# A change to a kernel

A Trainium2 kernel in Tile for eight cores. Each change is traced through the code before it is run; then its result is given, and at the end why.

## The inputs

From the reference program:

~~~python
kernel_name = 'mk_metaformer_d1_conv_nhwc256_r4_6ef7ac'
~~~

The reference program's inputs, by name, type and shape, before any split over the cores:

~~~text
x: bfloat16 [4, 48, 48, 64]
L0_conv_W_qkv: bfloat16 [64, 192]
L0_conv_b_qkv: bfloat16 [192]
L0_conv_W_proj: bfloat16 [64, 64]
L0_conv_b_proj: bfloat16 [64]
L0_ffn_router_w: bfloat16 [8, 64]
L0_ffn_w1: bfloat16 [8, 682, 64]
L0_ffn_w2: bfloat16 [8, 64, 682]
L0_ffn_w3: bfloat16 [8, 682, 64]
~~~

## The kernel

This version passes the check below.

~~~python
import numpy as np
import ml_dtypes
import concourse.bass as bass
from concourse import mybir
F32 = mybir.dt.float32
BF = mybir.dt.bfloat16
F16 = mybir.dt.float16
U16 = mybir.dt.uint16
U32 = mybir.dt.uint32
ALU = mybir.AluOpType
ACT = mybir.ActivationFunctionType
AX = mybir.AxisListType
CAP = 168
HT = 114
NE = 8
CH = (2, 0, 1)
SCALE = 8 ** -0.5
def input_shard_spec():
    return {"x": (("core_a", "core_b"), None, None, None)}
def _consts():
    p = np.arange(128)
    inv = 1.0 / 10000.0 ** (np.arange(2) / 2.0)
    n = np.arange(64)
    d = p % 8
    pos = np.where(d[:, None] < 4, (n // 8)[None, :], (n % 8)[None, :])
    ang = pos * inv[d % 2][:, None]
    f = np.zeros((128, 0), np.float32)
    cols = {}
    def add(store, name, a):
        cols[name] = (store["w"], a.shape[1])
        store["a"].append(a)
        store["w"] += a.shape[1]
    fs = {"a": [], "w": 0}
    add(fs, "cos", np.cos(ang).astype(np.float32))
    add(fs, "sin", np.sin(ang).astype(np.float32))
    h = (p % 64) // 8
    add(fs, "hmask", (h[:, None] == np.arange(8)[None, :]).astype(np.float32))
    add(fs, "eoff", np.tile(CAP * np.arange(8, dtype=np.float32)[None, :], (128, 1)))
    add(fs, "io8", np.tile(1.0 * np.arange(8, dtype=np.float32)[None, :], (128, 1)))
    add(fs, "qmask", (p[:, None] // 16 == np.arange(8)[None, :]).astype(np.float32))
    add(fs, "mhalf", np.full((128, 4), -0.5, np.float32))
    add(fs, "identf", np.eye(128, dtype=np.float32)[:, 0:9])
    bs = {"a": [], "w": 0}
    add(bs, "ident", np.eye(128))
    add(bs, "tri", 1.0 * (p[:, None] < p[None, :]))
    reg = np.where(n // 8 < 4, 0, np.where(n // 8 < 6, 1, 2))
    oh = (np.arange(3)[:, None] == reg[None, :]) * 1.0
    r1 = np.zeros((8, 128))
    r1[:3] = np.tile(oh, (1, 2))
    r2 = np.zeros((8, 512))
    r2[:3] = np.tile(-1e30 * (1 - oh), (1, 8))
    ss = {"a": [], "w": 0}
    add(ss, "noh", -np.kron(np.eye(8), np.ones((1, 64))))
    add(ss, "reg1", r1)
    add(ss, "reg2", r2)
    sa = np.concatenate(ss["a"], 1).astype(ml_dtypes.bfloat16)
    fa = np.concatenate(fs["a"], 1).astype(np.float32)
    ba = np.concatenate(bs["a"], 1).astype(ml_dtypes.bfloat16)
    io = (p[:, None] % 16 == p[None, :] % 16).astype(np.float16)
    return fa, ba, sa, io, cols
def kernel(tc, ins, outs):
    nc = tc.nc
    out = outs[0]
    fa, ba, sa, io, cols = _consts()
    sa_d = nc.inline_tensor(sa, "const_small")
    fa_d = nc.inline_tensor(fa, "const_f32")
    ba_d = nc.inline_tensor(ba, "const_bf16")
    io_d = nc.inline_tensor(io, "const_f16")
    import contextlib
    with contextlib.ExitStack() as es:
        cst = es.enter_context(tc.sbuf_pool(name="cst", bufs=1))
        wk = es.enter_context(tc.sbuf_pool(name="wk", bufs=1))
        ps = es.enter_context(tc.psum_pool(name="ps", bufs=1))
        V, A, G, T = nc.vector, nc.scalar, nc.gpsimd, nc.tensor
        SL = NE * CAP
        x = ins["x"]
        pid = nc.sync.partition_id()
        hh = pid % 2
        xf = x[0].rearrange("h w c -> (h w) c").rearrange("(t a p) c -> a p t c", a=2, p=128)
        xa = cst.tile([128, 9, 64], BF, name="xa")
        nc.sync.dma_start(out=xa[:, 6:9, :], in_=xf[bass.ds(hh, 1), :, 6:9, :].squeeze(0))
        nc.sync.dma_start(out=xa[:, 0:6, :], in_=xf[bass.ds(hh, 1), :, 0:6, :].squeeze(0))
        ba_s = cst.tile([128, ba.shape[1]], BF, name="ba_s")
        A.dma_start(out=ba_s[:], in_=ba_d[:, :])
        fa_s = cst.tile([128, fa.shape[1]], F32, name="fa_s")
        A.dma_start(out=fa_s[:], in_=fa_d[:, :])
        sa_s = cst.tile([8, sa.shape[1]], BF, name="sa_s")
        A.dma_start(out=sa_s[:], in_=sa_d[:, :])
        ones = cst.tile([128, 128], BF, name="ones")
        V.memset(ones[:], 1.0)
        def cf(name):
            o, w = cols[name]
            return fa_s[:, o:o + w]
        def cb(name):
            o, w = cols[name]
            return ba_s[:, o:o + w]
        def cs(name, r):
            o, w = cols[name]
            return sa_s[0:r, o:o + w]
        wqkv = cst.tile([65, 192], BF, name="wqkv")
        G.dma_start(out=wqkv[0:64, :], in_=ins["L0_conv_W_qkv"][:, :])
        G.dma_start(out=wqkv[64:65, :], in_=ins["L0_conv_b_qkv"][:].unsqueeze(0))
        wp = cst.tile([65, 64], BF, name="wp")
        G.dma_start(out=wp[0:64, :], in_=ins["L0_conv_W_proj"][:, :])
        G.dma_start(out=wp[64:65, :], in_=ins["L0_conv_b_proj"][:].unsqueeze(0))
        rw = cst.tile([8, 64], BF, name="rw")
        G.dma_start(out=rw[:], in_=ins["L0_ffn_router_w"][:, :])
        io_s = cst.tile([128, 128], F16, name="io_s")
        G.dma_start(out=io_s[:], in_=io_d[:, :])
        xr2 = x[0].rearrange("(r a) w c -> a r (w c)", a=2)
        xres = cst.tile([128, 3, 3, 64], BF, name="xres")
        for i in CH:
            r0 = 8 * i + 2
            segs = [(0, 8, r0)] if i < 2 else [(0, 6, r0), (6, 8, 0)]
            for (a, b, r) in segs:
                nc.sync.dma_start(
                    out=xres[16 * a:16 * b, i].rearrange("p s c -> p (s c)"),
                    in_=xr2[bass.ds(hh, 1), r:r + b - a, :].squeeze(0).rearrange("r (k d) -> r k d", k=16))
        wT, wtail = [], []
        for nm in ("L0_ffn_w1", "L0_ffn_w3"):
            t = cst.tile([128, 1, 2736], BF, name=f"T{nm}")
            u = cst.tile([128, 1, 16], BF, name=f"U{nm}")
            wf = ins[nm][:, :, :].rearrange("e h c -> (e h c)").rearrange("(r k) -> r k", k=128)
            V.memset(t[:, 0, 2728:2736], 0.0)
            nc.sync.dma_start_transpose(out=t[:, :, 0:2720], in_=wf[0:2720, :])
            nc.sync.dma_start_transpose(out=u[:], in_=wf[2712:2728, :])
            wT.append(t)
            wtail.append(u)
        w2n = cst.tile([128, 4, 684], BF, name="w2n")
        V.memset(w2n[:, :, 682:684], 0.0)
        nc.sync.dma_start(out=w2n[:, :, 0:682], in_=ins["L0_ffn_w2"][:, :, :].rearrange("e c h -> (e c) h").rearrange("(g p) h -> p g h", p=128))
        w2T = cst.tile([HT, 6, NE, 2, 64], BF, name="w2T")
        zz = cst.tile([96, SL // 96 * 128], BF, name="zz")
        G.memset(zz[:], 0.0)
        xd, xg = [], []
        for c in range(3):
            t = tc.dram_tile([SL, 128], BF, name=f"xd{c}")
            nc.sync.dma_start(out=t[:, :].rearrange("(p a) c -> p (a c)", p=96), in_=zz[:])
            xd.append(t)
            xg.append(cst.tile([128, 1, SL], BF, name=f"xg{c}"))
        def prep_w(g):
            for hf in range(2):
                tp = ps.tile([HT, 3, 128], BF, name="w2tp", tag="m0")
                for k in range(3):
                    o = 2 * HT * k + hf
                    T.transpose(tp[:, k, :], w2n[:, g, o:o + 2 * HT - 1:2], cb("ident"))
                A.copy(w2T[:, 3 * hf:3 * hf + 3, 2 * g:2 * g + 2], tp[:].rearrange("p q (e c) -> p q e c", e=2).unsqueeze(3).to_broadcast([HT, 3, 2, 2, 64]))
        wr = cst.tile([65, 128], BF, name="wr")
        wv4 = wqkv[:, 0:128].rearrange("p (a b c) -> p a b c", b=2, c=2)
        wr4 = wr[:, :].rearrange("p (a b c) -> p a b c", b=2, c=2)
        V.tensor_scalar(wr4[:, :, 0, :], wv4[:, :, 1, :], -1.0, None, ALU.mult)
        V.tensor_copy(wr4[:, :, 1, :], wv4[:, :, 0, :])
        rwx = cst.tile([9, 64], F32, name="rwx")
        rsum = cst.tile([8, 1], F32, name="rsum")
        rwT = cst.tile([64, 9], F32, name="rwT")
        rhi = cst.tile([65, 9], BF, name="rhi")
        rlo = cst.tile([65, 9], BF, name="rlo")
        wpT = cst.tile([64, 65], F32, name="wpT")
        m2f = cst.tile([65, 9], F32, name="m2f")
        mhi = cst.tile([65, 9], BF, name="mhi")
        mlo = cst.tile([65, 9], BF, name="mlo")
        def prep_router():
            V.memset(rwx[:], 1.0 / 64.0)
            V.tensor_reduce(rsum[:], rw[:], AX.X, ALU.add)
            V.tensor_scalar(rsum[:], rsum[:], -1.0 / 64.0, None, ALU.mult)
            V.tensor_scalar(rwx[0:8, :], rw[:], rsum[:], None, ALU.add)
            rt_ps = ps.tile([64, 9], F32, name="rt_ps", tag="w0")
            T.transpose(rt_ps[:], rwx[:], cf("identf")[0:9, 0:9])
            V.tensor_copy(rwT[:], rt_ps[:])
            V.tensor_copy(rhi[0:64], rwT[:])
            V.tensor_tensor(rlo[0:64], rwT[:], rhi[0:64], ALU.subtract)
            V.memset(rhi[64:65], 0.0)
            V.memset(rlo[64:65], 0.0)
            wpt_ps = ps.tile([64, 66], BF, name="wpt_ps", tag="w1")
            T.transpose(wpt_ps[:, 0:65], wp[:], cb("ident")[0:65, 0:65])
            V.tensor_copy(wpT[:], wpt_ps[:, 0:65])
            m2_ps = ps.tile([65, 9], F32, name="m2_ps", tag="w0")
            T.matmul(m2_ps[:], lhsT=wpT[:], rhs=rwT[:], start=True, stop=True)
            V.tensor_copy(m2f[:], m2_ps[:])
            V.tensor_copy(mhi[:], m2f[:])
            V.tensor_tensor(mlo[:], m2f[:], mhi[:], ALU.subtract)
        xnT, V2, QKbd, atw = [], [], [], []
        for c in range(3):
            t = cst.tile([65, 384], BF, name=f"xnT{c}")
            (G if c else V).memset(t[64:65, :], 1.0)
            xnT.append(t)
            t = cst.tile([128, 3, 2, 4, 2, 9], BF, name=f"V2{c}")
            G.memset(t[:], 0.0)
            V.memset(t[0:64, :, :, :, 0, 8:9], 1.0)
            V.memset(t[64:128, :, :, :, 1, 8:9], 1.0)
            V2.append(t)
            t = cst.tile([128, 3, 128], BF, name=f"QKbd{c}")
            V.memset(t[0:64, :, 64:128], 0.0)
            V.memset(t[64:128, :, 0:64], 0.0)
            QKbd.append(t)
            t = cst.tile([65, 384], BF, name=f"atw{c}")
            (G if c else V).memset(t[64:65, :], 1.0)
            atw.append(t)
        yT = cst.tile([128, 3, NE, CAP], BF, name="yT")
        x2a = cst.tile([128, 3, 3, 64], F32, name="x2a")
        gat = cst.tile([128, 3, 2, 3], F32, name="gat")
        grw = cst.tile([128, 3, 2, 3], F32, name="grw")
        Ma = cst.tile([128, 3, 3, 8], BF, name="Ma")
        oha = cst.tile([128, 3, 2, 3, 8], F32, name="oha")
        xnda = cst.tile([128, 3, 3, 2, 64], BF, name="xnda")
        wid = cst.tile([128, 3, 24], U16, name="wid")
        mhalf = cf("mhalf")
        last_exp = []
        cnt = [0]
        def rsqrt(ci, dst, ssq, eps):
            v = wk.tile([128, 3], F32, name=f"rsv{ci}")
            V.tensor_scalar(v[:], ssq, 1.0 / 64.0, eps, ALU.mult, ALU.add)
            with tc.high_priority():
                G.tensor_tensor(dst, v[:], mhalf[:, 0:3], ALU.pow)
        def chunk(ci):
            i = CH[ci]
            nt = lambda shape, dt, name: wk.tile(shape, dt, name=f"{name}{ci}")
            pt = lambda shape, dt, name, tag: ps.tile(shape, dt, name=name, tag=f"{tag}{ci}")
            xt = xa[:, 3 * i:3 * i + 3, :]
            s = nt([128, 3], F32, "ln_s")
            V.tensor_reduce(s[:], xt, AX.X, ALU.add)
            xc = nt([128, 3, 64], F32, "ln_xc")
            V.scalar_tensor_tensor(xc[:], s[:].unsqueeze(2).to_broadcast([128, 3, 64]), -1.0 / 64.0, xt, ALU.mult, ALU.add)
            sq = nt([128, 3, 64], F32, "ln_sq")
            V.tensor_tensor(sq[:], xc[:], xc[:], ALU.mult)
            ssq = nt([128, 3], F32, "ln_ssq")
            V.tensor_reduce(ssq[:], sq[:], AX.X, ALU.add)
            rs = nt([128, 3], F32, "ln_rs")
            rsqrt(ci, rs[:], ssq[:], 1e-6)
            xn = nt([128, 3, 64], BF, "xn")
            V.tensor_tensor(xn[:], xc[:], rs[:].unsqueeze(2).to_broadcast([128, 3, 64]), ALU.mult)
            yield
            tp = pt([64, 384], BF, "tp", "m")
            for j in range(3):
                T.transpose(tp[:, 128 * j:128 * j + 128], xn[:, j, :], cb("ident"))
            XT = xnT[ci]
            A.copy(XT[0:64, :], tp[:])
            XT3 = XT[:].rearrange("p (j t) -> p j t", j=3)
            t1 = nt([128, 6, 64], BF, "rope1")
            t2 = nt([128, 6, 64], BF, "rope2")
            rot = nt([128, 6, 64], BF, "rot")
            for (w, dst, tab, tg) in ((wqkv, t1, "cos", "m"), (wr, t2, "sin", "m")):
                qk = pt([128, 2, 192], F32, "qk", tg)
                for a in range(2):
                    for g in range(2):
                        T.matmul(qk[64 * g:64 * g + 64, a, :], lhsT=w[:, 64 * a:64 * a + 64],
                                 rhs=XT3[:, :, 64 * g:64 * g + 64], start=True, stop=True)
                V.tensor_tensor(dst[:], qk[:].rearrange("p a (j n) -> p (a j) n", j=3), cf(tab).unsqueeze(1).to_broadcast([128, 6, 64]), ALU.mult)
            V.tensor_tensor(rot[:], t1[:], t2[:], ALU.add)
            yield
            bd = QKbd[ci]
            for g in range(2):
                G.tensor_copy(bd[64 * g:64 * g + 64, :, 64 * g:64 * g + 64], rot[64 * g:64 * g + 64, 0:3])
            ex = nt([128, 3, 8, 64], BF, "qkex")
            hm = cf("hmask")
            for h in (7, 0, 1, 2, 6, 3, 4, 5):
                if h >= 6:
                    A.activation(ex[:, :, h, :], rot[:, 3:6], ACT.Copy, scale=hm[:, h:h + 1])
                else:
                    V.tensor_scalar(ex[:, :, h, :], rot[:, 3:6], hm[:, h:h + 1], None, ALU.mult)
            vp = pt([128, 3, 2, 4, 8], F32, "vp", "m")
            wv = wqkv[:, 128:192].rearrange("p (a b d) -> p b a d", b=2, d=8)
            for j in range(3):
                for a in range(2):
                    for b in range(2):
                        T.matmul(vp[64 * b:64 * b + 64, j, a], lhsT=XT3[:, j, 64 * a:64 * a + 64], rhs=wv[:, b], start=True, stop=True)
            v2 = V2[ci]
            for b in range(2):
                A.copy(v2[64 * b:64 * b + 64, :, :, :, b, 0:8].rearrange("p j a h d -> p (j a) h d"), vp[64 * b:64 * b + 64].rearrange("p j a h d -> p (j a) h d"))
            xrp = pt([64, 384], BF, "xrp", "m")
            for q in range(3):
                T.transpose(xrp[:, 128 * q:128 * q + 128], xres[:, i, q, :], cb("ident"))
            xrT = nt([65, 384], BF, "xrT")
            G.memset(xrT[64:65, :], 0.0)
            A.copy(xrT[0:64, :], xrp[:])
            yield
            pv = pt([128, 3, 4, 2, 2, 9], F32, "pv", "m")
            at = nt([128, 3, 4, 2, 8], BF, "at")
            msk = (i == 2)
            for j in range(3):
                S = ps.tile([128, 512], F32, name="S", tag=("w0" if j == 1 else f"s{ci}"))
                cnt[0] += 1
                T.matmul(S[:], lhsT=bd[:, j, :], rhs=ex[:, j].rearrange("p h n -> p (h n)"), start=True, stop=not msk)
                if msk:
                    T.matmul(S[:], lhsT=cs("reg1", 3), rhs=cs("reg2", 3), start=False, stop=True)
                mx = nt([128, 8], BF, "mx")
                V.tensor_reduce(mx[:], S[:].rearrange("p (h n) -> p h n", h=8), AX.X, ALU.max)
                mt = ps.tile([8, 128], BF, name="mt", tag="w1")
                T.transpose(mt[:], mx[:], cb("ident"))
                mT = nt([8, 128], BF, "mT")
                V.tensor_copy(mT[:], mt[:])
                T.matmul(S[:], lhsT=mT[:], rhs=cs("noh", 8), start=False, stop=True, skip_group_check=True)
                Pr = nt([128, 512], BF, f"Pr{j}_")
                last_exp.append(A.activation(Pr[:], S[:], ACT.Exp, scale=SCALE))
                PT = nt([128, 4, 128], BF, f"PT{j}_")
                nc.sync.dma_start_transpose(out=PT[:], in_=Pr[:])
                yield
                for h in range(4):
                    T.matmul(pv[:, j, h].rearrange("p a b d -> p a (b d)"), lhsT=PT[:, h, :], rhs=v2[:, j, :, h].rearrange("p a b d -> p a (b d)"), start=True, stop=True)
            rec = nt([128, 12, 2, 2], F32, "rec")
            pv5 = pv[:].rearrange("p j h a b d -> p (j h) a b d")
            V.reciprocal(rec[:], pv5[:, :, :, :, 8])
            for a in range(2):
                V.tensor_tensor(at[64 * a:64 * a + 64].rearrange("p j h b d -> p (j h) b d"), pv5[64 * a:64 * a + 64, :, a, :, 0:8],
                                rec[64 * a:64 * a + 64, :, a].unsqueeze(3).to_broadcast([64, 12, 2, 8]), ALU.mult)
            atp = pt([64, 3, 2, 64], BF, "atp", "m")
            for j in range(3):
                T.transpose(atp[:, j].rearrange("p g n -> p (g n)"), at[:, j].rearrange("p h b d -> p (h b d)"), cb("ident"))
            AW = atw[ci][0:64, :].rearrange("p (s w) -> p s w", s=8)
            for j in range(3):
                src = atp[:, j].rearrange("p g (s u) -> p g s u", s=8)
                for (u0, u1) in ([(0, 8)] if j < 2 else [(0, 6), (6, 8)]):
                    w0 = (16 * j + 4 + 2 * u0) % 48
                    dst = AW[:, :, w0:w0 + 2 * (u1 - u0)].rearrange("p s (u g) -> p g s u", g=2)
                    A.copy(dst, src[:, :, :, u0:u1])
            yield
            A3 = atw[ci][:].rearrange("p (t s) -> p t s", s=3)
            raw = pt([128, 3, 9], F32, "raw", "m")
            for q in range(3):
                xs = xrT[:, 128 * q:128 * q + 128]
                T.matmul(raw[:, q, :], lhsT=xs, rhs=rhi[:], start=True, stop=False)
                T.matmul(raw[:, q, :], lhsT=xs, rhs=rlo[:], start=False, stop=False)
                T.matmul(raw[:, q, :], lhsT=A3[:, :, q], rhs=mhi[:], start=False, stop=False)
                T.matmul(raw[:, q, :], lhsT=A3[:, :, q], rhs=mlo[:], start=False, stop=True)
            raws = nt([128, 3, 9], F32, "raws")
            V.tensor_copy(raws[:], raw[:])
            pr = pt([128, 3, 64], F32, "pr", "m")
            for q in range(3):
                T.matmul(pr[:, q, :], lhsT=A3[:, :, q], rhs=wp[:], start=True, stop=True)
            x2 = x2a[:, ci]
            V.tensor_tensor(x2, pr[:], xres[:, i], ALU.add)
            xc = nt([128, 3, 64], F32, "ln_xc")
            V.tensor_tensor(xc[:], x2, raws[:, :, 8:9].to_broadcast([128, 3, 64]), ALU.subtract)
            sq = nt([128, 3, 64], F32, "ln_sq")
            A.activation(sq[:], xc[:], ACT.Square)
            ssq = nt([128, 3], F32, "ln_ssq")
            V.tensor_reduce(ssq[:], sq[:], AX.X, ALU.add)
            rs = nt([128, 3], F32, "ln_rs")
            rsqrt(ci, rs[:], ssq[:], 1e-5)
            yield
            B8 = [128, 3, 8]
            t8 = nt([128, 3, 8], F32, "t8")
            e8 = nt([128, 3, 8], U32, "e8")
            for q in range(3):
                V.max(t8[:, q, :], raws[:, q, 0:8])
            for q in range(3):
                V.max_index(e8[:, q, :], t8[:, q, :], raws[:, q, 0:8])
            ef = nt([128, 2, 3], F32, "ef")
            V.tensor_copy(ef[:], e8[:, :, 0:2].rearrange("p q k -> p k q"))
            oh = oha[:, ci]
            V.tensor_tensor(oh.rearrange("p k q e -> p (k q) e"), ef[:].rearrange("p k q -> p (k q)").unsqueeze(2).to_broadcast([128, 6, 8]),
                            cf("io8").unsqueeze(1).to_broadcast([128, 6, 8]), ALU.is_equal)
            M = Ma[:, ci]
            V.tensor_tensor(M, oh[:, 0], oh[:, 1], ALU.add)
            rk = pt([128, 3, 8], F32, "rk", "m")
            for q in range(3):
                T.matmul(rk[:, q, :], lhsT=cb("tri"), rhs=M[:, q, :], start=True, stop=(q == 0))
                for qp in range(q):
                    T.matmul(rk[:, q, :], lhsT=ones[:], rhs=M[:, qp, :], start=False, stop=(qp == q - 1))
            xnd = xnda[:, ci]
            V.tensor_tensor(xnd[:, :, 0, :], xc[:], rs[:].unsqueeze(2).to_broadcast([128, 3, 64]), ALU.mult)
            A.copy(xnd[:, :, 1, :], xnd[:, :, 0, :])
            B28 = [128, 2, 3, 8]
            rks = nt([128, 3, 8], F32, "rks")
            inv = nt([128, 3, 8], F32, "inv")
            V.tensor_scalar(inv[:], rk[:], float(CAP), 65536.0, ALU.is_ge, ALU.mult)
            V.tensor_tensor(rks[:], rk[:], cf("eoff").unsqueeze(1).to_broadcast(B8), ALU.add)
            V.tensor_tensor(rks[:], rks[:], inv[:], ALU.add)
            tt = nt(B28, F32, "tt")
            idr = nt([128, 2, 3], F32, "idr")
            V.tensor_tensor(tt[:], oh, rks[:].unsqueeze(1).to_broadcast(B28), ALU.mult)
            V.tensor_reduce(idr[:], tt[:], AX.X, ALU.add)
            iu = nt([128, 2, 3], U32, "iu")
            V.tensor_copy(iu[:], idr[:])
            scs = []
            for q in range(3):
                for k in range(2):
                    sc = G.indirect_dma_start(xd[ci][:, :], bass.IndirectOffsetOnAxis(ap=iu[:, k, q:q + 1], axis=0),
                                              xnd[:, q].rearrange("p a c -> p (a c)"), None, oob_is_err=False)
                    for o in scs:
                        tc.declare_no_dep(sc.ins, o.ins, reason="disjoint rows")
                    scs.append(sc)
            xt_i = nc.sync.dma_start_transpose(out=xg[ci][:], in_=xd[ci][:, :])
            for o in scs:
                tc.add_manual_dep(xt_i.ins, o.ins.name, mybir.DependencyInfo(mybir.DependencyClass.Sync, mybir.DependencyReason.DATA), reason="gather after all scatters")
            yield
            d9 = nt([128, 3, 9], F32, "d9")
            V.tensor_tensor(d9[:, :, 0:8], raws[:, :, 0:8], t8[:, :, 0:1].to_broadcast(B8), ALU.subtract)
            V.tensor_tensor(d9[:, :, 8], t8[:, :, 1], t8[:, :, 0], ALU.subtract)
            V.tensor_tensor(d9[:], d9[:], rs[:].unsqueeze(2).to_broadcast([128, 3, 9]), ALU.mult)
            th = nt([128, 3, 9], F32, "th")
            A.activation(th[:], d9[:], ACT.Tanh, scale=0.5)
            z = nt([128, 3, 9], F32, "z")
            V.tensor_scalar(z[:], th[:], -1.0, 1.0, ALU.mult, ALU.add)
            V.reciprocal(z[:], z[:])
            V.scalar_tensor_tensor(z[:], th[:], 1.0, z[:], ALU.add, ALU.mult)
            Z = nt([128, 3], F32, "Z")
            V.tensor_reduce(Z[:], z[:, :, 0:8], AX.X, ALU.add)
            den = nt([128, 3], F32, "den")
            V.scalar_tensor_tensor(den[:], Z[:], 1e-9, z[:, :, 8], ALU.mult, ALU.add)
            V.tensor_scalar(den[:], den[:], 1.0, None, ALU.add)
            gt = grw[:, ci]
            V.reciprocal(gt[:, 0, :], den[:])
            V.tensor_tensor(gt[:, 1, :], gt[:, 0, :], z[:, :, 8], ALU.mult)
            val = nt([128, 2, 3], F32, "val")
            V.tensor_scalar(val[:], idr[:], 60000.0, None, ALU.is_lt)
            V.tensor_tensor(gat[:, ci], gt, val[:], ALU.mult)
            idx = nt([128, 2, 3], F32, "idx")
            V.tensor_scalar(idx[:], idr[:], float(SL - 1), None, ALU.min)
            D = nt([128, 6, 8], F16, "D")
            V.tensor_tensor(D[:], idx[:].rearrange("p k s -> p (k s)").unsqueeze(2).to_broadcast([128, 6, 8]), cf("qmask").unsqueeze(1).to_broadcast([128, 6, 8]), ALU.mult)
            for k in range(2):
                wps = pt([128, 24], F32, "wps", "m")
                T.matmul(wps[:], lhsT=io_s[:], rhs=D[:, 3 * k:3 * k + 3, :].rearrange("p a b -> p (a b)"), start=True, stop=True)
                V.tensor_copy(wid[64 * k:64 * k + 64, ci, :], wps[64 * k:64 * k + 64, :])
            yield
        def tails():
            for u, t in zip(wtail, wT):
                with tc.issue_after(last_exp[0].ins):
                    A.copy(t[:, 0, 2720:2728], u[:, 0, 8:16])
        HB = [("w0", "w1"), ("s0", "s1"), ("m1", "m2")]
        yps = {}
        def ffn_h(c, e, hf):
            hb = HB[(2 * (NE * c + e) + hf) % 3]
            h1 = ps.tile([HT, 3, CAP], F32, name="h1", tag=hb[0])
            h3 = ps.tile([HT, 3, CAP], F32, name="h3", tag=hb[1])
            lo = 64 * hf
            for m in range(3):
                r = 341 * e + HT * m
                for (hp, w) in ((h1, wT[0]), (h3, wT[1])):
                    T.matmul(hp[:, m, :], lhsT=w[lo:lo + 64, 0, r:r + HT], rhs=xg[c][lo:lo + 64, 0, e * CAP:(e + 1) * CAP], start=True, stop=True)
            hs_t = wk.tile([HT, 3, CAP], BF, name="hsil", bufs=4)
            hh_t = wk.tile([HT, 3, CAP], BF, name="hprod", bufs=4)
            with tc.issue_after(last_exp[-1].ins):
                A.activation(hs_t[:], h1[:], ACT.Silu)
            V.tensor_tensor(hh_t[:], hs_t[:], h3[:], ALU.mult)
            return hh_t
        def ffn_y(c, e, hts):
            if e % 3 == 0:
                yps[c] = ps.tile([128, 3, CAP], F32, name="yp", tag="m0")
            yp = yps[c]
            for q in range(6):
                T.matmul(yp[:, e % 3, :], lhsT=w2T[:, q, e].rearrange("p d c -> p (d c)"),
                         rhs=hts[q // 3][:, q % 3, :], start=(q == 0), stop=(q == 5))
            if e % 3 == 2 or e == NE - 1:
                eb = e - e % 3
                A.copy(yT[:, c, eb:e + 1, :], yp[:, 0:e + 1 - eb, :])
        obs = []
        def combine(ci):
            g = wk.tile([128, 384], BF, name="yg", bufs=2)
            G.indirect_copy(g[:], yT[:, ci].rearrange("p e c -> p (e c)"), wid[:, ci, :], True)
            pab = ps.tile([128, 3, 2, 64], F32, name="pab", tag="s2")
            o1 = wk.tile([128, 3, 64], F32, name="o1", bufs=2)
            ob = cst.tile([128, 3, 64], BF, name=f"ob{ci}")
            for q in range(3):
                T.matmul(pab[:, q].rearrange("p k c -> p (k c)"), lhsT=g[:, 128 * q:128 * q + 128], rhs=cb("ident"), start=True, stop=True)
            for q in range(3):
                V.scalar_tensor_tensor(o1[:, q, :], pab[:, q, 0], gat[:, ci, 0, q:q + 1], x2a[:, ci, q, :], ALU.mult, ALU.add)
            for q in range(3):
                V.scalar_tensor_tensor(ob[:, q, :], pab[:, q, 1], gat[:, ci, 1, q:q + 1], o1[:, q, :], ALU.mult, ALU.add)
            obs.append(ob)
        def spill_flag():
            ct = ps.tile([1, 24], F32, name="ct", tag="w0")
            for q in range(3):
                T.matmul(ct[:].rearrange("p (c e) -> p c e", c=3), lhsT=ones[:, 0:1], rhs=Ma[:, :, q, :], start=(q == 0), stop=(q == 2))
            cm = cst.tile([1, 1], F32, name="cm")
            V.tensor_reduce(cm[:], ct[:], AX.X, ALU.max)
            ci_ = cst.tile([1, 1], mybir.dt.int32, name="cmi")
            V.tensor_copy(ci_[:], cm[:])
            return ci_
        def spill_fix():
            sx = cst.tile([128, 384], BF, name="sx")
            go = cst.tile([128, 2, 3, 8], F32, name="sgo")
            dg = cst.tile([128, 2, 3], F32, name="sdg")
            with tc.For_i(0, 3) as ci:
                xnd = xnda[:, bass.ds(ci, 1)].squeeze(1)
                sp = ps.tile([128, 384], BF, name="spx", tag="w0")
                for q in range(3):
                    T.transpose(sp[:, 128 * q:128 * q + 128], xnd[:, q].rearrange("p a c -> p (a c)"), cb("ident"))
                A.copy(sx[:], sp[:])
                V.tensor_tensor(dg[:], grw[:, bass.ds(ci, 1)].squeeze(1), gat[:, bass.ds(ci, 1)].squeeze(1), ALU.subtract)
                V.tensor_tensor(go[:], oha[:, bass.ds(ci, 1)].squeeze(1), dg[:].unsqueeze(3).to_broadcast([128, 2, 3, 8]), ALU.mult)
                V.tensor_tensor(go[:, 0], go[:, 0], go[:, 1], ALU.add)
                with tc.For_i(0, NE) as e:
                    hp = []
                    wst = wk.tile([128, 2, 342], BF, name="wst")
                    for t, w in enumerate(wT):
                        V.tensor_copy(wst[:, t], w[:, 0, bass.ds(341 * e, 342)])
                    w2st = wk.tile([HT, 6, 64], BF, name="w2st")
                    V.tensor_copy(w2st[:], w2T[:, :, bass.ds(e, 1), 0, :].squeeze(2))
                    for m in range(6):
                        lo = 64 * (m // 3)
                        r = HT * (m % 3)
                        pr2 = []
                        for t, w in enumerate(wT):
                            h = ps.tile([HT, 384], F32, name=f"sh{t}", tag=HB[m % 3][t])
                            T.matmul(h[:], lhsT=wst[lo:lo + 64, t, r:r + HT], rhs=sx[lo:lo + 64, :], start=True, stop=True)
                            pr2.append(h)
                        u = wk.tile([HT, 384], BF, name="shs", bufs=2)
                        A.activation(u[:], pr2[0][:], ACT.Silu)
                        v = wk.tile([HT, 384], BF, name="shp", bufs=6)
                        V.tensor_tensor(v[:], u[:], pr2[1][:], ALU.mult)
                        hp.append(v)
                    y = ps.tile([128, 3, 64], F32, name="sy", tag="m0")
                    for q in range(3):
                        for m in range(6):
                            T.matmul(y[:, q], lhsT=hp[m][:, 128 * q:128 * q + 128], rhs=w2st[:, m], start=(m == 0), stop=(m == 5))
                    x2 = x2a[:, bass.ds(ci, 1)].squeeze(1)
                    t3 = wk.tile([128, 3, 64], F32, name="st3")
                    V.tensor_tensor(t3[:], y[:], go[:, 0, :, bass.ds(e, 1)].to_broadcast([128, 3, 64]), ALU.mult)
                    V.tensor_tensor(x2, x2, t3[:], ALU.add)
        gens = [chunk(ci) for ci in range(3)]
        NS = 12
        SK = 12
        for t in range(NS + 2 * SK):
            if t == 2 * SK:
                tails()
                for g in range(4):
                    prep_w(g)
            for ci in range(3):
                if 0 <= t - SK * ci < NS:
                    next(gens[ci], None)
            if t == 1:
                prep_router()
        seq = [(c, e) for c in range(3) for e in range(NE)]
        halves = [(c, e, hf) for (c, e) in seq for hf in range(2)]
        done = {}
        nh = 0
        cmi = spill_flag()
        over = nc.values_load(cmi[0:1, 0:1], min_val=0, max_val=384)
        state = [0]
        def ffn(ks):
            with tc.manual_schedule(engines={mybir.EngineType.PE}):
                for k in ks:
                    c, e = seq[k]
                    while state[0] < min(len(halves), 2 * k + 4):
                        h = halves[state[0]]
                        done[h] = ffn_h(*h)
                        state[0] += 1
                    ffn_y(c, e, [done[(c, e, 0)], done[(c, e, 1)]])
                    if c > 0 and e == 2:
                        combine(c - 1)
        KIF = NE
        ffn(range(KIF))
        with tc.If(over > CAP):
            spill_fix()
        ffn(range(KIF, 3 * NE))
        with tc.manual_schedule(engines={mybir.EngineType.PE}):
            combine(2)
        every = [cst.tile([128, 8, 192], BF, name=f"ev{c}") for c in range(3)]
        with tc.collective(replica_groups=[list(range(8))], shared_outs=[e[:] for e in every], sems=3) as cc:
            for c in range(3):
                cc.remote_dma_broadcast_einops(every[c][:], obs[c][:].rearrange("p s c -> p (s c)"), remote_sem=cc.sems[c], repeat="R p f -> S p R f")
            for c in range(3):
                cc.wait_inc(cc.sems[c], 16, acquire=[every[c][:]])
        q = 0
        for c in range(3):
            i = CH[c]
            for r in range(8):
                b, h_ = r // 2, r % 2
                segs = [(0, 8)] if i < 2 else [(0, 6), (6, 8)]
                for (a0, a1) in segs:
                    h0 = (16 * i + 4 + h_ + 2 * a0) % 48
                    dst = out[b, h0:h0 + 2 * (a1 - a0) - 1:2, :, :].rearrange("h w c -> h (w c)").rearrange("h (k d) -> h k d", k=16)
                    eng = nc.sync if c < 2 else (nc.sync, nc.scalar, nc.gpsimd)[q % 3]
                    q += 1
                    eng.dma_start(out=dst, in_=every[c][16 * a0:16 * a1, r, :])
~~~

## The check

Each version is built for the chip and then run in the instruction-level simulator with its race detector on. The run must end, and the outputs must be finite and agree with the reference within bounds. A version can fail by a data race, a semaphore race, a deadlock, NaN or inf, wrong values, a read of memory that it has not written, or a refusal by the build. The simulator fills memory that was never written with NaN and refuses most reads of bytes that still belong to an earlier tile. Tile gives a tile its slot at its first write; tiles of one tag take their slots in the order in which the code first writes them, while other ready work may be reordered; a deadlock over slots is found when the kernel is built.

## Change 1, to the kernel above

~~~diff
--- before.py
+++ after.py
@@ -117,15 +117,22 @@
                     out=xres[16 * a:16 * b, i].rearrange("p s c -> p (s c)"),
                     in_=xr2[bass.ds(hh, 1), r:r + b - a, :].squeeze(0).rearrange("r (k d) -> r k d", k=16))
         wT, wtail = [], []
-        for nm in ("L0_ffn_w1", "L0_ffn_w3"):
-            t = cst.tile([128, 1, 2736], BF, name=f"T{nm}")
+        WO = 16
+        for t_, nm in enumerate(("L0_ffn_w1", "L0_ffn_w3")):
+            t = cst.tile([128, 1, WO + 2736], BF, name=f"T{nm}")
             u = cst.tile([128, 1, 16], BF, name=f"U{nm}")
-            wf = ins[nm][:, :, :].rearrange("e h c -> (e h c)").rearrange("(r k) -> r k", k=128)
-            V.memset(t[:, 0, 2728:2736], 0.0)
-            nc.sync.dma_start_transpose(out=t[:, :, 0:2720], in_=wf[0:2720, :])
-            nc.sync.dma_start_transpose(out=u[:], in_=wf[2712:2728, :])
+            flat = ins[nm][:, :, :].rearrange("e h c -> (e h c)")
+            wf = flat[0:2728 * 128].rearrange("(r k) -> r k", k=128) if t_ == 0 else flat[64:64 + 2727 * 128].rearrange("(r k) -> r k", k=128)
+            last = 2728 - t_
+            V.memset(t[:, 0, WO + 2727:], 0.0)
+            nc.sync.dma_start_transpose(out=t[:, :, WO:WO + 2720], in_=wf[0:2720, :])
+            nc.sync.dma_start_transpose(out=u[:], in_=wf[last - 16:last, :])
             wT.append(t)
             wtail.append(u)
+        fl3 = ins["L0_ffn_w3"][:, :, :].rearrange("e h c -> (e h c)")
+        edge = cst.tile([128, 1], BF, name="edge")
+        G.dma_start(out=edge[64:128, :], in_=fl3[0:64].unsqueeze(1))
+        G.dma_start(out=edge[0:64, :], in_=fl3[5455 * 64:5456 * 64].unsqueeze(1))
         w2n = cst.tile([128, 4, 684], BF, name="w2n")
         V.memset(w2n[:, :, 682:684], 0.0)
         nc.sync.dma_start(out=w2n[:, :, 0:682], in_=ins["L0_ffn_w2"][:, :, :].rearrange("e c h -> (e c) h").rearrange("(g p) h -> p g h", p=128))
@@ -415,41 +422,49 @@
                 V.tensor_copy(wid[64 * k:64 * k + 64, ci, :], wps[64 * k:64 * k + 64, :])
             yield
         def tails():
-            for u, t in zip(wtail, wT):
+            for t_, (u, t) in enumerate(zip(wtail, wT)):
                 with tc.issue_after(last_exp[0].ins):
-                    A.copy(t[:, 0, 2720:2728], u[:, 0, 8:16])
+                    A.copy(t[:, 0, WO + 2720:WO + 2728 - t_], u[:, 0, 8 + t_:16])
+            with tc.issue_after(last_exp[0].ins):
+                A.copy(wT[1][64:128, 0, WO - 1:WO], edge[64:128, :])
+            with tc.issue_after(last_exp[0].ins):
+                A.copy(wT[1][0:64, 0, WO + 2727:WO + 2728], edge[0:64, :])
         HB = [("w0", "w1"), ("s0", "s1"), ("m1", "m2")]
         yps = {}
         def ffn_h(c, e, hf):
             hb = HB[(2 * (NE * c + e) + hf) % 3]
             h1 = ps.tile([HT, 3, CAP], F32, name="h1", tag=hb[0])
             h3 = ps.tile([HT, 3, CAP], F32, name="h3", tag=hb[1])
-            lo = 64 * hf
             for m in range(3):
-                r = 341 * e + HT * m
-                for (hp, w) in ((h1, wT[0]), (h3, wT[1])):
-                    T.matmul(hp[:, m, :], lhsT=w[lo:lo + 64, 0, r:r + HT], rhs=xg[c][lo:lo + 64, 0, e * CAP:(e + 1) * CAP], start=True, stop=True)
+                r = WO + 341 * e + HT * m
+                for (hp, w, p) in ((h1, wT[0], hf), (h3, wT[1], 1 - hf)):
+                    lo = 64 * p
+                    rr = r - (1 if (hp is h3 and hf == 0) else 0)
+                    T.matmul(hp[:, m, :], lhsT=w[lo:lo + 64, 0, rr:rr + HT], rhs=xg[c][lo:lo + 64, 0, e * CAP:(e + 1) * CAP], start=True, stop=True)
             hs_t = wk.tile([HT, 3, CAP], BF, name="hsil", bufs=4)
             hh_t = wk.tile([HT, 3, CAP], BF, name="hprod", bufs=4)
             with tc.issue_after(last_exp[-1].ins):
                 A.activation(hs_t[:], h1[:], ACT.Silu)
             V.tensor_tensor(hh_t[:], hs_t[:], h3[:], ALU.mult)
             return hh_t
-        def ffn_y(c, e, hts):
-            if e % 3 == 0:
-                yps[c] = ps.tile([128, 3, CAP], F32, name="yp", tag="m0")
+        def ytag():
+            cnt[0] += 1
+            return ("m0", "s2")[cnt[0] % 2]
+        def ffn_y(c, e, hf, ht):
+            if e % 3 == 0 and hf == 0:
+                yps[c] = ps.tile([128, 3, CAP], F32, name="yp", tag=ytag())
             yp = yps[c]
-            for q in range(6):
-                T.matmul(yp[:, e % 3, :], lhsT=w2T[:, q, e].rearrange("p d c -> p (d c)"),
-                         rhs=hts[q // 3][:, q % 3, :], start=(q == 0), stop=(q == 5))
-            if e % 3 == 2 or e == NE - 1:
+            for m in range(3):
+                T.matmul(yp[:, e % 3, :], lhsT=w2T[:, 3 * hf + m, e].rearrange("p d c -> p (d c)"),
+                         rhs=ht[:, m, :], start=(hf == 0 and m == 0), stop=(hf == 1 and m == 2))
+            if hf == 1 and (e % 3 == 2 or e == NE - 1):
                 eb = e - e % 3
                 A.copy(yT[:, c, eb:e + 1, :], yp[:, 0:e + 1 - eb, :])
         obs = []
         def combine(ci):
             g = wk.tile([128, 384], BF, name="yg", bufs=2)
             G.indirect_copy(g[:], yT[:, ci].rearrange("p e c -> p (e c)"), wid[:, ci, :], True)
-            pab = ps.tile([128, 3, 2, 64], F32, name="pab", tag="s2")
+            pab = ps.tile([128, 3, 2, 64], F32, name="pab", tag=ytag())
             o1 = wk.tile([128, 3, 64], F32, name="o1", bufs=2)
             ob = cst.tile([128, 3, 64], BF, name=f"ob{ci}")
             for q in range(3):
@@ -485,14 +500,15 @@
                     hp = []
                     wst = wk.tile([128, 2, 342], BF, name="wst")
                     for t, w in enumerate(wT):
-                        V.tensor_copy(wst[:, t], w[:, 0, bass.ds(341 * e, 342)])
+                        V.tensor_copy(wst[0:64, t], w[0:64, 0, bass.ds(WO + 341 * e, 342)])
+                        V.tensor_copy(wst[64:128, t], w[64:128, 0, bass.ds(WO - t + 341 * e, 342)])
                     w2st = wk.tile([HT, 6, 64], BF, name="w2st")
                     V.tensor_copy(w2st[:], w2T[:, :, bass.ds(e, 1), 0, :].squeeze(2))
                     for m in range(6):
-                        lo = 64 * (m // 3)
                         r = HT * (m % 3)
                         pr2 = []
                         for t, w in enumerate(wT):
+                            lo = 64 * ((m // 3) ^ t)
                             h = ps.tile([HT, 384], F32, name=f"sh{t}", tag=HB[m % 3][t])
                             T.matmul(h[:], lhsT=wst[lo:lo + 64, t, r:r + HT], rhs=sx[lo:lo + 64, :], start=True, stop=True)
                             pr2.append(h)
@@ -528,23 +544,22 @@
         nh = 0
         cmi = spill_flag()
         over = nc.values_load(cmi[0:1, 0:1], min_val=0, max_val=384)
-        state = [0]
-        def ffn(ks):
+        N = len(halves)
+        def ffn(n0, n1):
             with tc.manual_schedule(engines={mybir.EngineType.PE}):
-                for k in ks:
-                    c, e = seq[k]
-                    while state[0] < min(len(halves), 2 * k + 4):
-                        h = halves[state[0]]
-                        done[h] = ffn_h(*h)
-                        state[0] += 1
-                    ffn_y(c, e, [done[(c, e, 0)], done[(c, e, 1)]])
-                    if c > 0 and e == 2:
-                        combine(c - 1)
-        KIF = NE
-        ffn(range(KIF))
+                for n in range(n0, n1):
+                    if n < N:
+                        done[n] = ffn_h(*halves[n])
+                    if n >= 3:
+                        c, e, hf = halves[n - 3]
+                        ffn_y(c, e, hf, done[n - 3])
+                        if c > 0 and e == 2 and hf == 1:
+                            combine(c - 1)
+        KIF = 2 * NE + 3
+        ffn(0, KIF)
         with tc.If(over > CAP):
             spill_fix()
-        ffn(range(KIF, 3 * NE))
+        ffn(KIF, N + 3)
         with tc.manual_schedule(engines={mybir.EngineType.PE}):
             combine(2)
         every = [cst.tile([128, 8, 192], BF, name=f"ev{c}") for c in range(3)]
~~~

### Trace

1. Hunks in order.
   - Weight load: `t` grows to 2752 columns with `WO = 16`. For w3 (`t_ == 1`) the DRAM view starts 64 elements late and has 2727 rows. The zero memset moves to `WO + 2727:`. A new tile `edge` [128,1] is filled by two gpsimd DMAs.
   - `tails`: shifted column counts, and two one-column copies into `wT[1]`.
   - `ffn_h`: w1 uses partition half `hf`, w3 uses half `1 - hf`, with `rr = r - 1` for h3 at `hf == 0`.
   - `ytag`: `yp` and `pab` alternate over PSUM tags `m0` and `s2`, using the shared `cnt`.
   - `ffn_y`: called once per half, so the accumulation is split into 3 + 3 matmuls.
   - `spill_fix`: `wst` is copied in two partition halves, and `lo` depends on `t`.
   - Driver: loop over halves with lag 3, `KIF = 19`, end `N + 3 = 51`.

2. Does the shifted w3 view put each row where it is read? The flat tensor has 8*682 = 5456 rows of 64, which is 2728*128 elements. With `flat[64:64 + 2727 * 128]`, view row r holds weight row 2r+1 in elements 0..63 and row 2r+2 in 64..127. After the transpose, odd row 2s+1 is on partitions 0..63 at column WO+s. Even row 2s is on partitions 64..127 at column WO+s-1. Missing are row 0 (upper half, column WO-1 = 15) and row 5455 (lower half, column WO+2727). `edge[64:128]` takes `fl3[0:64]`, which is row 0, and `edge[0:64]` takes `fl3[5455 * 64:5456 * 64]`. Both holes are filled by the right rows.

3. Tail columns. For w1, `last = 2728`, so u holds rows 2712..2727. `u[:, 0, 8:16]` is rows 2720..2727 and goes to WO+2720..WO+2727. For w3, `last = 2727`, so u holds rows 2711..2726. `u[:, 0, 9:16]` is rows 2720..2726, seven columns into `WO + 2720:WO + 2727`. Shapes and rows match.

4. Is any column read before it is written? Columns 0..14 of both tiles, and column 15 outside the upper half of w3, are never written. The lowest reads in `ffn_h` at e=0, m=0 are w1 at 16, w3 lower half (hf=1) at 16, and w3 upper half (hf=0) at 15, which `A.copy(wT[1][64:128, 0, WO - 1:WO], ...)` wrote. The highest read is e=7, m=2: r = WO+2387+228 = WO+2615, ending at WO+2728. The memset covers WO+2727..WO+2735, so column WO+2728 is zero. w3 upper stops at WO+2727, also zero. The 342nd hidden row meets the zeroed `w2n[:, :, 682:684]`, so it adds nothing. The unwritten columns stay unread.

5. Are the new operands legal? The transpose output starts at column 16, which is 32 bytes in. The Trainium skill's DMA page asks for 32-byte SBUF alignment, a 2-byte dtype and a partition dim that is a multiple of 16; 2720 and 16 qualify, and both transposes stay on the sync queue. The DRAM offset is 128 bytes, aligned to the element. The `edge` DMAs move 64 two-byte elements to disjoint partitions, with [64,1] on both sides. SBUF growth is about 100 bytes per partition.

6. Do h1 and h3 now collide, since they use different row tiles side by side? h1 and h3 have separate tags, hence separate banks. Inside one bank all three m matmuls use one half: h1 always `hf`, h3 always `1 - hf`. The skill's PSUM page warns of two row tiles writing one bank at once. The next user of the pair is half n+3, whose parity is flipped. Its first write has to wait for the release by `A.activation(hs_t[:], h1[:], ...)` and `V.tensor_tensor(hh_t[:], hs_t[:], h3[:], ...)`, which depend on the earlier matmuls. lhsT and rhs share the same `lo`, and `xg` carries x twice because `xnd[:, :, 1, :]` copies `xnd[:, :, 0, :]`. No collision is left.

7. Can the split accumulation lose its partial sum? For e, start is at hf=0, m=0 and stop at hf=1, m=2. Between them PE runs only `ffn_h(n)`, which writes tags w0, w1, s0, s1, m1, m2. `yp` is in m0 or s2. `combine` comes only after hf=1 of e=2. The next e starts its group after the previous one has ended, so clearing the written bits of the bank harms nothing. The group is alone in its bank while open.

8. Tag sequence. The chunks raise `cnt` to 9 (three S per chunk). Then c0: e0 m0, e3 s2, e6 m0. c1: e0 s2, combine(0) m0, e3 s2, e6 m0. c2: e0 s2, combine(1) m0, e3 s2, e6 m0. combine(2) s2. Each occupant ends with a ScalarE copy or the combine's VectorE reads before the next but one. `s2` was last held by chunk 2's S at j=2, whose Exp is earlier in code, so the first `yp` on s2 follows it.

9. Could the lag-3 order deadlock? At trip n PE issues `ffn_h(n)`, then `ffn_y(n-3)`. n=0..2 issue only h; n=3 issues h(3), y(0). Tag pair n%3 at n=3 needs Silu and multiply of half 0. `hprod` has four slots: half 4's write needs half 0's slot, read by y(0) issued at n=3. A middle trip n=24 runs h(24), y(21) = (1,2,1), then combine(0), whose `yT[:, 0]` was complete after y(15). The last, n=50, runs y(47). No wait points forward.

10. The `If` boundary: `ffn(0, 19)` ends with y(15) = (0,7,1), a closed group whose copy is issued. Halves 16, 17, 18 have `hprod` slots 0, 1, 2 live across the branch; `spill_fix` uses `shs` and `shp`, so they are kept. Its PSUM tags w0..m2 are released by the Silu and multiply of 16..18, and m0 by c0's last `yT` copy. combine(0) at n=24 follows the branch, so it sees the corrected `x2a`.

11. `spill_fix` values: the upper half of w3 starts at `WO - 1 + 341 * e`, matching step 2, and `lo = 64 * ((m // 3) ^ t)` gives w3 the opposite half. For e=7 the lower half ends at WO+2728, inside the tile.

12. Nothing traced leads to a failure. The riskiest access is the h3 read at column 15, closed by the `edge[64:128, :]` copy. Next is the parity flip per bank, closed by the release waits. A residual doubt is the builder's view of the tiny `edge` DMAs, whose acceptance the printed lines do not show. The forecast is a pass.

Verdict before the run: it passes the check (chance of passing: 84 in 100).

### Result

The version passed the check.

## Why change 1 passed

A near version deadlocked:

~~~text
concourse.bass_interp.DeadlockException: Deadlock detected!
Tile sy_1452 (needed by I-1363, BassTileConditionalBlock from kernel.py::545) is waiting for a slot of tag 'm0' of pool 'ps' (bufs=1); all of that tag's slots are held by yp_1325.
If the tiles on a line above must be live at the same time, raise bufs= for their tag or give some of them another tag.
Core 0, ins I-1478, InstMatmult from kernel.py::431 deadlocked waiting for instruction I-1437, InstMatmult from kernel.py::497 to start in instruction I-1478
Core 0, ins I-1479, InstMatmult from kernel.py::431 deadlocked waiting for instruction I-1439, InstMatmult from kernel.py::497 to start in instruction I-1479
[cut]
~~~

From that version to this one (the hunks that bear on the fault; 5 others are left out):

~~~diff
--- before.py
+++ after.py
@@ -436,12 +448,15 @@
             V.tensor_tensor(hh_t[:], hs_t[:], h3[:], ALU.mult)
             return hh_t
-        def ffn_y(c, e, hts):
-            if e % 3 == 0:
-                yps[c] = ps.tile([128, 3, CAP], F32, name="yp", tag="m0")
+        def ytag():
+            cnt[0] += 1
+            return ("m0", "s2")[cnt[0] % 2]
+        def ffn_y(c, e, hf, ht):
+            if e % 3 == 0 and hf == 0:
+                yps[c] = ps.tile([128, 3, CAP], F32, name="yp", tag=ytag())
             yp = yps[c]
-            for q in range(6):
-                T.matmul(yp[:, e % 3, :], lhsT=w2T[:, q, e].rearrange("p d c -> p (d c)"),
-                         rhs=hts[q // 3][:, q % 3, :], start=(q == 0), stop=(q == 5))
-            if e % 3 == 2 or e == NE - 1:
+            for m in range(3):
+                T.matmul(yp[:, e % 3, :], lhsT=w2T[:, 3 * hf + m, e].rearrange("p d c -> p (d c)"),
+                         rhs=ht[:, m, :], start=(hf == 0 and m == 0), stop=(hf == 1 and m == 2))
+            if hf == 1 and (e % 3 == 2 or e == NE - 1):
                 eb = e - e % 3
                 A.copy(yT[:, c, eb:e + 1, :], yp[:, 0:e + 1 - eb, :])
@@ -529,21 +545,20 @@
         cmi = spill_flag()
         over = nc.values_load(cmi[0:1, 0:1], min_val=0, max_val=384)
-        state = [0]
-        def ffn(ks):
+        N = len(halves)
+        def ffn(n0, n1):
             with tc.manual_schedule(engines={mybir.EngineType.PE}):
-                for k in ks:
-                    c, e = seq[k]
-                    while state[0] < min(len(halves), 2 * k + 4):
-                        h = halves[state[0]]
-                        done[h] = ffn_h(*h)
-                        state[0] += 1
-                    ffn_y(c, e, [done[(c, e, 0)], done[(c, e, 1)]])
-                    if c > 0 and e == 2:
-                        combine(c - 1)
-        KIF = 10
-        ffn(range(KIF))
+                for n in range(n0, n1):
+                    if n < N:
+                        done[n] = ffn_h(*halves[n])
+                    if n >= 3:
+                        c, e, hf = halves[n - 3]
+                        ffn_y(c, e, hf, done[n - 3])
+                        if c > 0 and e == 2 and hf == 1:
+                            combine(c - 1)
+        KIF = 2 * NE + 3
+        ffn(0, KIF)
         with tc.If(over > CAP):
             spill_fix()
-        ffn(range(KIF, 3 * NE))
+        ffn(KIF, N + 3)
         with tc.manual_schedule(engines={mybir.EngineType.PE}):
             combine(2)
~~~

The easiest place to break is `with tc.If(over > CAP)`. `spill_fix` allocates `sy` on tag `m0`, whose pool has bufs=1, so no unfinished `yp` may hold `m0` there.

`KIF = 2 * NE + 3` is 19. `ffn(0, KIF)` ends at n = 18, and its last `ffn_y` is for half 15, (0, 7, 1). There `hf == 1 and (e % 3 == 2 or e == NE - 1)` is true, so the copy to `yT` closes c = 0's last `yp`, which sits on `m0`. Halves 16 to 18 leave only `hprod` tiles open.

The near version had `KIF = 10`. `ffn(range(KIF))` ran k = 8 and 9, (1, 0) and (1, 1). `yp` for c = 1 was opened at e = 0 on `m0`, and its copy waits for e = 2, after the If. The message says so: `sy_1452`, needed by the conditional block, waits for a slot of `m0` held by `yp_1325`. The rule, one slot per tag until release, comes from the message.

`ytag()` also puts c = 1's first `yp` on `s2`, which `spill_fix` does not use; a later `KIF` with it is not run. The original kernel was protected by `KIF = NE`.

The trace in hindsight. Step 10 decided it: "ends with y(15) = (0,7,1), a closed group", with `m0` released by c = 0's last `yT` copy. Recounted: n stops at 18 and 18 - 3 = 15. Steps 8 and 9 recount as well: `cnt` is 9 after the chunks, so the first `yp` gets `m0`, and c = 1's first gets `s2`. Step 12 ranked the column 15 read as riskiest, though the near version broke at the If; step 10 had covered that. The pass settles step 12's doubt about the builder accepting the `edge` DMAs. It says nothing about the chip.

To carry over. When a change moves the point where a conditional block splits a software-pipelined loop, list which single-slot PSUM tiles are still open at that point and check that the block allocates none of their tags.
